# A change to a kernel

A Trainium2 kernel in raw Bass. Each change is traced through the code before it is run; then its result is given, and at the end why.

## The inputs

From the reference program:

~~~python
kernel_name = 'mk_xattn_ffn_d1_seqx_r4_246e97'
~~~

The reference program's inputs, by name, type and shape:

~~~text
x: float32 [2, 1024, 256]
ctx_1024: float32 [2, 77, 256]
L0_xattn_Wq: float32 [256, 256]
L0_xattn_bq: float32 [256]
L0_xattn_Wk: float32 [256, 256]
L0_xattn_bk: float32 [256]
L0_ffn_Wr: float32 [256, 8]
L0_ffn_W1: float32 [8, 256, 1024]
L0_ffn_b1: float32 [8, 1024]
L0_ffn_W2: float32 [8, 1024, 256]
L0_ffn_b2: float32 [8, 256]
~~~

## The kernel

This version passes the check below. Parts that the changes do not touch are left out, as marked.

~~~python
from contextlib import ExitStack
import concourse.bass as bass
from concourse import mybir
ALU = mybir.AluOpType
ACT = mybir.ActivationFunctionType
AXX = mybir.AxisListType.X
F32 = mybir.dt.float32
F16 = mybir.dt.float16
I32 = mybir.dt.int32
P = 128
D = 256
KD = D // P
B, S = 2, 1024
CTX = 77
E, F = 8, 1024
FC = F // P
TOKENS = B * S
TILES = TOKENS // P
TPB = S // P
GT = 4
GROUPS = TILES // GT
SLOTS = (TOKENS + E * (P - 1)) // P
MIN_SLOTS = TOKENS // P
ST = SLOTS + 1
ROW = D + 4
MEAN, RSTD, PMAX = D, D + 1, D + 2
EPS = 1e-5
ATT_SCALE = 1.0 / 32.0
XS = 64.0
WS = 64.0
HS = 16.0
WE = 2 * KD * F
PIECE = 1024
PIECES = E * 4
RING = 6
LATE_RING = 4
FAR = 8192.0
def build(nc, x, ctx, wq, bq, wk, bk, wr, w1, b1, w2, b2, out):
    assert SLOTS >= E and (TOKENS + 1) < FAR
    with ExitStack() as stack:
        def sb(name, shape, dt=F32):
            return stack.enter_context(nc.sbuf_tensor(name, shape, dt))
        def sem(name):
            return stack.enter_context(nc.semaphore(name))
        scratch = nc.dram_tensor("token_rows", [TOKENS + 1, ROW], F32, kind="Internal").ap()
        w1_pair = sb("w1_pair", [P, E * WE], F16)
        w2_pair = sb("w2_pair", [P, E * WE], F16)
        stage = sb("stage", [P, LATE_RING, PIECE])
        b2_rep = sb("b2_rep", [P, E * D])
        b1_T = sb("b1_T", [P, E * FC])
        gathered = sb("gathered", [P, SLOTS * ROW])
        xT = [gathered[:, g * 1024:(g + 1) * 1024].rearrange("p (k n) -> p k n", k=KD) for g in range(GROUPS)]
        probs = gathered[:, 4096:4096 + GT * 80].rearrange("p (j c) -> p j c", j=GT)
        wq_sb = gathered[:, 4416:4928].rearrange("p (k d) -> p k d", k=KD)
# ... lines 55 to 67 left out
        before = sb("before", [P, P], F16)
# ... lines 69 to 107 left out
        place = gathered[:, 4224:4352]
        more = sb("more", [P, E, TILES - 1])
        extra = sb("extra", [P, E])
        last = sb("last", [P, E])
        base = sb("base", [P, E])
        pos = sb("pos", [P, TILES], I32)
        pos_row = sb("pos_row", [P, TILES], I32)
        pos_rowf = sb("pos_rowf", [P, TILES])
        pos_slot = sb("pos_slot", [P, TILES], I32)
        slot_eq = gathered[:, 0:TILES * ST // 2].bitcast(F16).rearrange("p (t s) -> p t s", t=TILES)
        done_e = sb("done_e", [1, ST, E])
        slot_ef = sb("slot_ef", [1, ST])
        slot_w = sb("slot_w", [1, ST], I32)
        slot_b1 = sb("slot_b1", [1, ST], I32)
        slot_b2 = sb("slot_b2", [1, ST], I32)
        empty = sb("empty", [P, ST])
        from_row = sb("from_row", [P, ST], I32)
        to_row = sb("to_row", [P, ST], I32)
        out_sb = [probsT[:, i * D:(i + 1) * D] for i in range(2)]
        y_sb = sb("y_sb", [P, D])
        psum = stack.enter_context(nc.psum_tensor("psum", [P, 8, 512], F32))
        bank = [psum[:, i, :] for i in range(8)]
# ... lines 130 to 134 left out
        ps_total = bank[3][:, 256:384]
        ps_inv = bank[3][:, 384:384 + ST]
        ps_h = [[bank[0], bank[1]], [bank[2], bank[3]]]
        ps_x = [bank[4][:, 0:D], bank[6][:, 0:D]]
        ps_y = [bank[5], bank[7]]
        ctx_in, wk_in, wq_in, small_in, b1_in, b2_in = (sem(n) for n in (
            "ctx_in", "wk_in", "wq_in", "small_in", "b1_in", "b2_in"))
        x_in = [sem(f"x_in{g}") for g in range(GROUPS)]
        piece_in = [sem(f"piece_in{r}") for r in range(RING)]
        rows_out = [sem(f"rows_out{b}") for b in range(B)]
# ... lines 145 to 160 left out
        slot_ready, onehot_ready, onehot_by_pool, inv_ready, index_ready, table_ready = (sem(n) for n in (
            "slot_ready", "onehot_ready", "onehot_by_pool", "inv_ready", "index_ready", "table_ready"))
# ... lines 163 to 174 left out
        def place_of(i):
            if i >= EARLY_PIECES:
                return (i - EARLY_PIECES) % LATE_RING
            if i in POOL_PIECES:
                return LATE_RING + POOL_PIECES.index(i) % (RING - LATE_RING)
            return sum(n not in POOL_PIECES for n in range(i)) % LATE_RING
        def before_in_place(i):
            return max((n for n in range(i) if place_of(n) == place_of(i)), default=None)
        def piece_views(i):
# ... lines 184 to 187 left out
            if kind < 2:
                src = w1[e, kind * P:(kind + 1) * P, :]
                at = e * WE + kind * F
                return src, place, w1_pair[:, at:at + F], w1_pair[:, at + KD * F:at + (KD + 1) * F]
            half = (kind - 2) * (F // 2)
            src = w2[e, half:half + F // 2, :].rearrange("(c p) d -> p c d", p=P)
            at = e * WE + (kind - 2) * 2 * PIECE
            pair = w2_pair[:, at:at + 2 * PIECE].rearrange("p (c t d) -> p c t d", t=2, d=D)
            return src, place.rearrange("p (c d) -> p c d", d=D), pair[:, :, 0, :], pair[:, :, 1, :]
        def wait_split(engine, i):
            if i in POOL_PIECES:
                engine.wait_ge(lo_by_pool, POOL_PIECES.index(i) + 1)
            else:
                engine.wait_ge(lo_by_dve, sum(n not in POOL_PIECES for n in range(i + 1)))
        def wait_lo(engine, i):
            by_pool = sum(1 for n in range(i + 1) if n in POOL_PIECES)
            if by_pool:
                engine.wait_ge(lo_by_pool, by_pool)
            if i + 1 - by_pool:
                engine.wait_ge(lo_by_dve, i + 1 - by_pool)
        STATS = [("x", g) for g in range(GROUPS)] + [("x1", g) for g in range(GROUPS)]
        seq_of = {key: n for n, key in enumerate(STATS)}
        block = stack.enter_context(nc.Block())
        def slot_offsets(table, engine, width):
            _, values = nc.values_load_multi_w_load_instructions(
                table[0:1, 0:ST], engines=[engine], min_val=0, max_val=(E - 1) * width,
                skip_runtime_bounds_check_because="the table is clamped to the last expert where it is written")
            return values[:SLOTS], values[SLOTS]
        def steps_in_use(engine, in_use, step, last_step):
            def from_step(s):
                if s + 1 == SLOTS:
                    last_step(s)
                    return
                with engine.If(in_use > s + 1):
                    step(s)
                    from_step(s + 1)
                with engine.Else():
                    last_step(s)
            for s in range(MIN_SLOTS - 1):
                step(s)
            from_step(MIN_SLOTS - 1)
        @block.sync
        def _(sp):
            def load_x(g):
                b, i = divmod(g, TPB // GT)
                sp.dma_start(rows[:, g * GT:(g + 1) * GT, 0:D], x_v[b, i]).then_inc(x_in[g], 16)
            sp.dma_start(wk_sb, wk.rearrange("(k p) d -> p k d", p=P)).then_inc(wk_in, 16)
            sp.dma_start(ctx_sb[:, :, 0:D], ctx.rearrange("b c d -> c b d")).then_inc(ctx_in, 16)
            sp.dma_start(wq_sb, wq.rearrange("(k p) d -> p k d", p=P)).then_inc(wq_in, 16)
            load_x(0)
            sp.dma_start(wr_sb[:, :, :], wr.rearrange("(k p) e -> p k e", p=P)).then_inc(small_in, 16)
            with nc.allow_non_contiguous_dma(reason="two bias vectors of 256 elements"):
                sp.dma_start(bk_sb[:, :], bk.rearrange("(k p) -> p k", p=P)).then_inc(small_in, 16)
                sp.dma_start(bq_sb[:, :], bq.rearrange("(k p) -> p k", p=P)).then_inc(small_in, 16)
            sp.dma_start(b1_sb, b1.rearrange("e (c p) -> (e c) p", p=P)).then_inc(b1_in, 16)
            def load_piece(i):
                if before_in_place(i) is not None:
                    wait_split(sp, before_in_place(i))
                src, dst, _, _ = piece_views(i)
                sp.dma_start(dst, src).then_inc(piece_in[place_of(i)], 16)
            def store_rows(b):
                sp.wait_ge(rows_ready, b + 1)
                sp.dma_start(rows_v[b], rows[:, b * TPB:(b + 1) * TPB, :]).then_inc(rows_out[b], 16)
            def relay(s):
                sp.wait_ge(got[s % AHEAD], 16 * (s // AHEAD + 1))
                sp.sem_inc(landed, 1)
            for i in range(EARLY_PIECES + LATE_RING):
                load_piece(i)
                if i in LOAD_X_AFTER:
                    load_x(1 + LOAD_X_AFTER.index(i))
                if i == RING:
                    sp.wait_ge(filled, 1)
                    sp.dma_start(scratch[0:1, :], zero_row[:, :]).then_inc(zero_out, 16)
            store_rows(0)
            wait_lo(sp, EARLY_PIECES - 1)
            sp.dma_start(b2_rep[:, :], b2.rearrange("e d -> (e d)").partition_broadcast(P)).then_inc(b2_in, 16)
            store_rows(1)
            for s in range(SLOTS):
                relay(s)
                if AHEAD - 1 <= s < AHEAD - 1 + LATE_PIECES - LATE_RING:
                    load_piece(EARLY_PIECES + LATE_RING + s - (AHEAD - 1))
        @block.gpsimd
        def _(pool):
            pool.memset(zero_row[:, :], 0.0)
            pool.memset(ident[:, :], 0.0)
            pool.memset(before[:, :], 1.0)
            pool.memset(not_first[:, :], 1.0)
            pool.memset(ones16[:, :], 1.0)
            pool.memset(neg_mean, -1.0 / D)
            pool.memset(ones8[:, :], 1.0)
            pool.memset(neg_half[:, :], -0.5).then_inc(filled, 1)
            pool.wait_ge(filled, 1)
            pool.affine_select(out=ident[:, :], in_=ident[:, :], pattern=[[-1, P]], compare_op=ALU.not_equal,
                               fill=1.0, base=0, channel_multiplier=1).then_inc(consts, 1)
            pool.affine_select(out=before[:, :], in_=before[:, :], pattern=[[1, P]], compare_op=ALU.is_gt,
                               fill=0.0, base=0, channel_multiplier=-1)
            nf = not_first[:, :].rearrange("p (e t) -> p e t", e=E)
            pool.affine_select(out=nf, in_=nf, pattern=[[0, E], [1, TILES]], compare_op=ALU.is_gt,
                               fill=0.0, base=0, channel_multiplier=0)
            pool.iota(iota_r[:, :], pattern=[[1, P]], base=0, channel_multiplier=0,
                      allow_small_or_imprecise_dtypes=True)
            pool.iota(iota_s[:, :], pattern=[[1, ST]], base=0, channel_multiplier=0)
            pool.iota(token1[:, :].rearrange("p (b j) -> p b j", b=B), pattern=[[S, B], [1, TPB]], base=1,
                      channel_multiplier=TPB, allow_small_or_imprecise_dtypes=True)
            pool.iota(rev[:, :], pattern=[[-1, E]], base=E, channel_multiplier=0,
                      allow_small_or_imprecise_dtypes=True)
            pool.iota(steps128[:, :], pattern=[[P, TILES - 1]], base=P, channel_multiplier=0,
                      allow_small_or_imprecise_dtypes=True).then_inc(consts, 1)
            pieces = list(POOL_PIECES)
            def split(n):
                for _ in range(min(n, len(pieces))):
                    i = pieces.pop(0)
                    _, st, hi, lo = piece_views(i)
                    pool.wait_ge(piece_hi, i + 1)
                    pool.tensor_tensor(lo, st, hi, ALU.subtract).then_inc(lo_by_pool, 1)
            for n, (_, g) in enumerate(STATS):
                pool.wait_ge(var_ready, n + 1)
                pool.tensor_tensor(rows[:, g * GT:(g + 1) * GT, RSTD], rows[:, g * GT:(g + 1) * GT, RSTD],
                                   neg_half[:, :], ALU.pow).then_inc(rstd_ready, 1)
                split(SPLIT_POOL[n])
            def gather(s):
                pool.indirect_dma_start(
                    out=gathered[:, s * ROW:(s + 1) * ROW], out_offset=None, in_=scratch[:, :],
                    in_offset=bass.IndirectOffsetOnAxis(ap=from_row[:, s:s + 1], axis=0),
                    bounds_check=TOKENS, oob_is_err=False).then_inc(got[s % AHEAD], 16)
            pool.wait_ge(slot_ready, 1)
            for t in range(DVE_ONEHOTS, TILES):
                pool.tensor_scalar(row_onehot[:, t, :], iota_r[:, :], pos_rowf[:, t:t + 1], token1[:, t:t + 1],
                                   ALU.is_equal, ALU.mult).then_inc(onehot_by_pool, 1)
            pool.wait_ge(index_ready, 2)
            pool.wait_ge(zero_out, 16)
            for b in range(B):
                pool.wait_ge(rows_out[b], 16)
            for s in range(AHEAD):
                gather(s)
            pool.wait_ge(table_ready, 1)
            _, (in_use,) = nc.values_load_multi_w_load_instructions(
                slot_b1[0:1, SLOTS:ST], engines=[mybir.EngineType.Pool], min_val=MIN_SLOTS, max_val=SLOTS,
                skip_runtime_bounds_check_because="the number of slots is bounded by the shapes")
            def scatter(s):
                pool.wait_ge(out_ready, s + 1)
                pool.indirect_dma_start(
                    out=out_rows, out_offset=bass.IndirectOffsetOnAxis(ap=to_row[:, s:s + 1], axis=0),
                    in_=out_sb[s % 2], in_offset=None,
                    bounds_check=TOKENS - 1, oob_is_err=False).then_inc(stored[s % 2], 16)
            def step(s):
                for n in range(AHEAD + 2 * s, AHEAD + 2 * s + 2):
                    if n < SLOTS:
                        pool.wait_ge(got[n % AHEAD], 16 * (n // AHEAD))
                        gather(n)
                if s % 2 == 0:
                    split(1)
                scatter(s)
            def last_step(s):
                scatter(s)
                for q in range(2):
                    pool.wait_ge(stored[q], 16 * ((s + 2 - q) // 2))
            steps_in_use(pool, in_use, step, last_step)
        @block.scalar
        def _(act):
            def copy_xT(g):
                act.wait_ge(xT_ready, g + 1)
                for k in range(KD):
                    ins = nc.scalar.copy(xT[g][:, k, :], ps_xT[k][:, :])
                ins.then_inc(xT_copied, 1)
            def split_hi(i):
                _, st, hi, _ = piece_views(i)
                act.wait_ge(piece_in[place_of(i)], 16 * sum(place_of(n) == place_of(i) for n in range(i + 1)))
                if i in POOL_PIECES:
                    nc.scalar.activation(st, st, ACT.Copy, scale=WS).then_inc(piece_scaled, 1)
                    act.wait_ge(piece_scaled, POOL_PIECES.index(i) + 1)
                    nc.scalar.activation(hi, st, ACT.Copy).then_inc(piece_hi, 1)
                else:
                    nc.scalar.activation(hi, st, ACT.Copy, scale=WS).then_inc(piece_hi, 1)
            todo = list(range(EARLY_PIECES))
            def split(n):
                for _ in range(min(n, len(todo))):
                    split_hi(todo.pop(0))
            act.wait_ge(setup_T, 1)
            nc.scalar.copy(wkT[:, 0, :], bank[0][:, 0:D])
            nc.scalar.copy(wkT[:, 1, :], bank[1][:, 0:D])
            for b in range(B):
                nc.scalar.copy(ctxT[:, :, b * CTX:(b + 1) * CTX],
                               bank[2][:, b * 2 * CTX:(b + 1) * 2 * CTX].rearrange("p (k c) -> p k c", k=KD))
            act.wait_ge(setup_T, 2)
            nc.scalar.copy(b1_T[:, :], bank[3][:, 0:E * FC]).then_inc(setup_TC, 1)
            act.wait_ge(setup_k, 1)
            act.wait_ge(small_in, 48)
            for k in range(KD):
                ins = nc.scalar.activation(kT[:, k, :], bank[5][:, k * B * CTX:(k + 1) * B * CTX], ACT.Identity,
                                           bias=bk_sb[:, k:k + 1])
            ins.then_inc(setup_kC, 1)
            copy_xT(0)
            split(SPLIT_ACT[0])
            act.wait_ge(setup_q, 1)
            for k in range(KD):
                nc.scalar.copy(qkT[:, k, :, 0:CTX], bank[7][:, k * B * CTX:(k + 1) * B * CTX]
                               .rearrange("p (b c) -> p b c", b=B))
            nc.scalar.copy(qbias[:, :], bank[6][:, 0:B * CTX]).then_inc(setup_qC, 1)
            act.wait_ge(ctx_wr_ready, 1)
            nc.scalar.copy(ctx_sb[:, :, D:D + E], bank[5][0:CTX, 0:B * E].rearrange("c (b e) -> c b e", e=E)
                           ).then_inc(ctx_wr_copied, 1)
            def exps(g):
                act.wait_ge(nbias_ready, g + 1)
                if g:
                    act.wait_ge(pT_ready, g)
                for j in range(GT):
                    ins = nc.scalar.activation(probs[:, j, 0:CTX], scaled[:, j, :], ACT.Exp,
                                               bias=nbias[:, j:j + 1], scale=ATT_SCALE,
                                               accum_out=ssum[:, g * GT + j:g * GT + j + 1])
                ins.then_inc(exp_ready, 1)
            def copy_pT(g):
                act.wait_ge(pT_ready, g + 1)
                if g:
                    act.wait_ge(att_ready, g)
                nc.scalar.copy(probsT[0:CTX, :], ps_pT[0:CTX, :]).then_inc(pT_copied, 1)
            def logit_exp(b):
                act.wait_ge(ldiff_ready, b + 1)
                nc.scalar.activation(lexp[:, :, :], lscaled[:, :, :], ACT.Exp).then_inc(lexp_ready, 1)
            split(SPLIT_ACT[1])
            for g in range(GROUPS):
                exps(g)
                if g + 1 < GROUPS:
                    copy_xT(g + 1)
                split(SPLIT_ACT[2])
                copy_pT(g)
                split(SPLIT_ACT[3])
                if g == 2:
                    logit_exp(0)
            split(len(todo))
            todo = list(range(EARLY_PIECES, PIECES))
            logit_exp(1)
            def x_high(s):
                q = s % 2
                act.wait_ge(fT_ready, s + 1)
                if s >= 2:
                    act.wait_ge(mm1_ready, 2 * s - 2)
                nc.scalar.activation(x_hi[q], ps_x[q], ACT.Copy, scale=XS).then_inc(xhi_ready, 1)
            def gelus(s, half):
                q = s % 2
                act.wait_ge(mm1_ready, 2 * s + half + 1)
                if s >= 1:
                    act.wait_ge(hlo_ready, 2 * s - 1 + half)
                for c in range(half * 4, half * 4 + 4):
                    ins = nc.scalar.activation(h[:, c * P:(c + 1) * P], ps_h[q][half][:, (c % 4) * P:(c % 4 + 1) * P],
                                               ACT.Gelu, bias=b1_T[:, bass.ds(b1_at[s] + c, 1)],
                                               scale=1.0 / (XS * WS))
                ins.then_inc(gelu_ready, 1)
            act.wait_ge(chosen_ready, 2)
            nc.scalar.activation(nbias[:, 0:1], nbias[:, 1:2], ACT.Gelu)
            act.wait_ge(table_ready, 1)
            b1_at, in_use = slot_offsets(slot_b1, mybir.EngineType.Activation, FC)
            x_high(0)
            x_high(1)
            gelus(0, 0)
            def step(s):
                gelus(s, 1)
                if s + 2 < SLOTS:
                    x_high(s + 2)
                gelus(s + 1, 0)
                split(2 - s % 2)
            steps_in_use(act, in_use, step, lambda s: gelus(s, 1))
        @block.tensor
        def _(pe):
            def mm(o, lhsT, rhs, start, stop):
                return nc.tensor.matmul(o, lhsT, rhs, start=start, stop=stop)
            def transposes(g):
                pe.wait_ge(x_in[g], 16)
                if g:
                    pe.wait_ge(xT_copied, g)
                else:
                    pe.wait_ge(setup_TC, 1)
                for k in range(KD):
                    for j in range(GT):
                        ins = nc.tensor.transpose(ps_xT[k][:, j * P:(j + 1) * P],
                                                  rows[:, g * GT + j, k * P:(k + 1) * P], ident[:, :])
                ins.then_inc(xT_ready, 1)
# ... lines 465 to 476 left out
            pe.wait_ge(b1_in, 16)
            nc.tensor.transpose(bank[3][:, 0:E * FC], b1_sb, ident[0:E * FC, 0:E * FC]).then_inc(setup_T, 1)
            pe.wait_ge(small_in, 48)
            for k in range(KD):
# ... lines 481 to 505 left out
            def scores(g):
                b = g * GT // TPB
                pe.wait_ge(xT_copied, g + 1)
                if g:
                    pe.wait_ge(nbias_ready, g)
                for j in range(GT):
                    for k in range(KD):
                        ins = mm(ps_sc[:, j, 0:CTX + E], xT[g][:, k, j * P:(j + 1) * P], qkT[:, k, b, :],
                                 k == 0, k == KD - 1)
                ins.then_inc(score_ready, 1)
            def probs_T(g):
                pe.wait_ge(probs_ready, g + 1)
                if g:
                    pe.wait_ge(pT_copied, g)
                for j in range(GT):
                    ins = nc.tensor.transpose(ps_pT[0:CTX, j * P:(j + 1) * P], probs[:, j, 0:CTX], ident[:, :])
                ins.then_inc(pT_ready, 1)
            def attend(g):
                b = g * GT // TPB
                pe.wait_ge(pT_copied, g + 1)
                if g:
                    pe.wait_ge(x1_ready, g)
                for j in range(GT):
                    ins = mm(ps_att[:, j, :], probsT[0:CTX, j * P:(j + 1) * P], ctx_sb[:, b, :], True, True)
                ins.then_inc(att_ready, 1)
            pe.wait_ge(setup_qC, 1)
            pe.wait_ge(ctx_wr_copied, 1)
            scores(0)
            transposes(1)
            for g in range(GROUPS):
                if g + 1 < GROUPS:
                    scores(g + 1)
                probs_T(g)
                if g + 2 < GROUPS:
                    transposes(g + 2)
                attend(g)
            pe.wait_ge(chosen_ready, 2)
            pe.wait_ge(consts, 2)
            chosen_all = chosen[:, :, :].rearrange("p e t -> p (e t)")
            mm(ps_rank, before[:, :], chosen_all, True, True)
            mm(ps_total, ones16[:, :], chosen_all, True, True).then_inc(rank_ready, 1)
            pe.wait_ge(slot_ready, 2)
            for t in range(TILES):
                if t < DVE_ONEHOTS:
# ... lines 550 to 554 left out
            def slot_T(s):
                q = s % 2
                pe.wait_ge(xs_ready, s + 1)
                if s >= 2:
                    pe.wait_ge(xlo_ready, s - 1)
                for k in range(KD):
                    ins = nc.tensor.transpose(ps_x[q][:, k * P:(k + 1) * P], xs[q][:, k * P:(k + 1) * P], ident[:, :])
                ins.then_inc(fT_ready, 1)
            def w1_at(at, lo, k, c):
                return w1_pair[:, bass.ds(at + (lo * KD * F + k * F + c * P), P)]
            def w2_at(at, c, n):
                return w2_pair[:, bass.ds(at + c * 2 * D, n * D)]
            def addresses(after, this, c):
                if after is not None:
                    for k in range(KD):
                        for lo in range(2):
                            pe.lower_ap(w1_at(after, lo, k, c), for_matmul_weights=True)
                if this is not None:
                    pe.lower_ap(w2_at(this, c - 1, 2))
            def layer1(s, c):
                q = s % 2
                if c == 0:
                    pe.wait_ge(xlo_ready, s + 1)
                    if s < E:
                        wait_lo(pe, 4 * s + 3)
                if c % 4 == 0 and s >= 2:
                    pe.wait_ge(gelu_ready, 2 * s - 3 + c // 4)
                o = ps_h[q][c // 4][:, (c % 4) * P:(c % 4 + 1) * P]
                terms = [(lo, v, k) for k in range(KD) for lo, v in ((1, x_hi[q]), (0, x_lo[q]), (0, x_hi[q]))]
                for n, (lo, v, k) in enumerate(terms):
                    ins = mm(o, w1_at(w_at[s], lo, k, c), v[:, k * P:(k + 1) * P], n == 0, n == len(terms) - 1)
                if c % 4 == 3:
                    ins.then_inc(mm1_ready, 1)
            def layer2(s, c):
                q, hc = s % 2, slice(c * P, (c + 1) * P)
                if c == 0 and s >= 2:
                    pe.wait_ge(y_ready, s - 1)
                if c % 4 == 0:
                    pe.wait_ge(hlo_ready, 2 * s + c // 4 + 1)
                both = [lambda: mm(ps_y[q][:, :], h_hi[q][:, hc], w2_at(w_at[s], c, 2), c == 0, c == FC - 1),
                        lambda: mm(ps_y[q][:, 0:D], h_lo[q][:, hc], w2_at(w_at[s], c, 1), False, False)]
                for product in (both if c == 0 else both[::-1]):
                    ins = product()
                if c == FC - 1:
                    ins.then_inc(mm2_ready, 1)
            pe.wait_ge(table_ready, 1)
            w_at, in_use = slot_offsets(slot_w, mybir.EngineType.PE, WE)
            slot_T(0)
            slot_T(1)
            for c in range(FC):
                addresses(w_at[0], None, c)
                layer1(0, c)
            def step(s):
                for c in range(FC + 1):
                    addresses(w_at[s + 1] if c < FC else None, w_at[s] if c else None, c)
                    if c < FC:
                        layer1(s + 1, c)
                    if c == 1 and s + 2 < SLOTS:
                        slot_T(s + 2)
                    if c:
                        layer2(s, c - 1)
            def last_step(s):
                for c in range(FC):
                    addresses(None, w_at[s], c + 1)
                    layer2(s, c)
            steps_in_use(pe, in_use, step, last_step)
        @block.vector
        def _(dve):
            steps = [0]
            def link(ins):
                steps[0] += 1
                ins.then_inc(dve_step, 1)
                dve.wait_ge(dve_step, steps[0])
            def split_lo(i):
                _, st, hi, lo = piece_views(i)
                dve.wait_ge(piece_hi, i + 1)
                nc.vector.scalar_tensor_tensor(lo, st, WS, hi, ALU.mult, ALU.subtract
                                               ).then_inc(lo_by_dve, 1)
            todo = [i for i in range(EARLY_PIECES) if i not in POOL_PIECES]
            def split(n):
                for _ in range(min(n, len(todo))):
                    split_lo(todo.pop(0))
            def stats_of(g):
                for j in range(GT):
                    ins = nc.vector.bn_stats(stats[:, j, :], rows[:, g * GT + j, 0:D])
                link(ins)
                for j in range(GT):
                    ins = nc.vector.bn_aggr(rows[:, g * GT + j, MEAN:MEAN + 2], stats[:, j, :])
                link(ins)
                nc.vector.tensor_scalar(rows[:, g * GT:(g + 1) * GT, RSTD], rows[:, g * GT:(g + 1) * GT, RSTD],
                                        EPS, None, ALU.add).then_inc(var_ready, 1)
# ... lines 646 to 660 left out
            def normalise(g):
                dve.wait_ge(exp_ready, g + 1)
                link(nc.vector.reciprocal(rsum[:, :], ssum[:, g * GT:(g + 1) * GT]))
                nc.vector.tensor_tensor(probs[:, :, 0:CTX], probs[:, :, 0:CTX],
                                        rsum[:, :].unsqueeze(2).to_broadcast([P, GT, CTX]), ALU.mult
                                        ).then_inc(probs_ready, 1)
            def add_logits(g):
                dve.wait_ge(att_ready, g + 1)
                tiles = slice(g * GT, (g + 1) * GT)
                nc.vector.tensor_tensor(logits[:, tiles, :], ps_att[:, :, D:D + E], logit_x[:, tiles, :], ALU.add
                                        ).then_inc(logits_ready, 1)
            def add_attention(g):
                dve.wait_ge(xT_ready, g + 1)
                tiles = slice(g * GT, (g + 1) * GT)
                nc.vector.tensor_tensor(rows[:, tiles, 0:D], ps_att[:, :, 0:D], rows[:, tiles, 0:D], ALU.add
                                        ).then_inc(x1_ready, 1)
                dve.wait_ge(x1_ready, g + 1)
            def route(b):
                tiles = slice(b * TPB, (b + 1) * TPB)
                dve.wait_ge(logits_ready, (b + 1) * TPB // GT)
                link(nc.vector.reduce_max(lmax[:, :], logits[:, tiles, :], AXX))
                link(nc.vector.tensor_tensor(ldiff[:, :, :], logits[:, tiles, :],
                                             lmax[:, :].unsqueeze(2).to_broadcast([P, TPB, E]), ALU.subtract))
                link(nc.vector.scalar_tensor_tensor(lrev[:, :, :], ldiff[:, :, :], 0.0,
                                                    rev[:, :].unsqueeze(1).to_broadcast([P, TPB, E]),
                                                    ALU.is_equal, ALU.mult))
                link(nc.vector.reduce_max(lrmax[:, :], lrev[:, :, :], AXX))
                nc.vector.tensor_tensor(chosen[:, :, tiles].rearrange("p e t -> p t e"), lrev[:, :, :],
                                        lrmax[:, :].unsqueeze(2).to_broadcast([P, TPB, E]),
                                        ALU.is_equal).then_inc(chosen_ready, 1)
            def scale_logits(b):
                tiles = slice(b * TPB, (b + 1) * TPB)
                dve.wait_ge(rstd_ready, seq_of["x1", (b + 1) * TPB // GT - 1] + 1)
                if b:
                    dve.wait_ge(lexp_ready, b)
                nc.vector.tensor_tensor(lscaled[:, :, :], ldiff[:, :, :],
                                        rows[:, tiles, RSTD:RSTD + 1].to_broadcast([P, TPB, E]),
                                        ALU.mult).then_inc(ldiff_ready, 1)
            def largest_prob(b):
                tiles = slice(b * TPB, (b + 1) * TPB)
                dve.wait_ge(lexp_ready, b + 1)
                link(nc.vector.reduce_sum(lsum[:, :], lexp[:, :, :], AXX))
                nc.vector.reciprocal(rows[:, tiles, PMAX], lsum[:, :]).then_inc(rows_ready, 1)
# ... lines 704 to 715 left out
            dve.wait_ge(wr_mean_ready, 1)
            link(nc.vector.tensor_tensor(wr_sb[:, :, :], wr_sb[:, :, :],
                                         bank[4][:, 0:E].unsqueeze(1).to_broadcast([P, KD, E]), ALU.add))
            nc.vector.tensor_copy(qkT[:, :, :, CTX:CTX + E], wr_sb[:, :, :].unsqueeze(2).to_broadcast([P, KD, B, E])
                                  ).then_inc(wr_centred, 1)
            for g in range(2):
                dve.wait_ge(x_in[g], 16)
                stats_of(g)
                split(SPLIT_DVE[g])
            for g in range(GROUPS):
                if g == 0:
                    dve.wait_ge(setup_qC, 1)
                scale_scores(g)
                if g + 2 < GROUPS:
                    dve.wait_ge(x_in[g + 2], 16)
                    stats_of(g + 2)
                split(SPLIT_DVE[2])
                normalise(g)
                if g:
                    add_logits(g - 1)
                    add_attention(g - 1)
                    stats_of(g - 1)
                split(SPLIT_DVE[3])
                if g == 2:
                    route(0)
                    scale_logits(0)
                    split(1)
                    largest_prob(0)
            split(len(todo))
            todo = [i for i in range(EARLY_PIECES, PIECES) if i not in POOL_PIECES]
            add_logits(GROUPS - 1)
            route(1)
            add_attention(GROUPS - 1)
            dve.wait_ge(rank_ready, 1)
            link(nc.vector.tensor_tensor_scan(upto[:, :], not_first[:, :], ps_total, 0.0, ALU.mult, ALU.add))
            stats_of(GROUPS - 1)
            counts = upto[:, :].rearrange("p (e t) -> p e t", e=E)[:, :, TILES - 1:TILES]
            link(nc.vector.tensor_tensor(more[:, :, :], counts.to_broadcast([P, E, TILES - 1]),
                                         steps128[:, :].unsqueeze(1).to_broadcast([P, E, TILES - 1]), ALU.is_gt))
            nc.vector.tensor_tensor(place[:, :], upto[:, :], ps_total, ALU.subtract)
            link(nc.vector.reduce_sum(extra[:, :], more[:, :, :], AXX))
            nc.vector.tensor_tensor(place[:, :], place[:, :], ps_rank, ALU.add)
            link(nc.vector.tensor_tensor_scan(last[:, :], ones8[:, :], extra[:, :], 0.0, ALU.add, ALU.add))
            scale_logits(1)
            link(nc.vector.scalar_tensor_tensor(base[:, :], last[:, :], -1.0, extra[:, :], ALU.add, ALU.subtract))
            place3 = place[:, :].rearrange("p (e t) -> p e t", e=E)
            link(nc.vector.scalar_tensor_tensor(place3, base[:, :].unsqueeze(2).to_broadcast([P, E, TILES]), float(P),
                                                place3, ALU.mult, ALU.add))
            link(nc.vector.tensor_tensor(place3, place3, chosen[:, :, :], ALU.mult))
            with nc.allow_low_precision(reason="a sum of integers below 2^24, one of them not zero"):
                link(nc.vector.reduce_sum(pos[:, :], place3.rearrange("p e t -> p t e"), AXX))
            largest_prob(1)
            link(nc.vector.tensor_scalar(pos_row[:, :], pos[:, :], P - 1, None, ALU.bitwise_and))
            nc.vector.tensor_copy(pos_rowf[:, :], pos_row[:, :]).then_inc(slot_ready, 1)
            link(nc.vector.tensor_scalar(pos_slot[:, :], pos[:, :], P.bit_length() - 1, None, ALU.logical_shift_right))
            nc.vector.tensor_tensor(slot_eq[:, :, :], iota_s[:, :].unsqueeze(1).to_broadcast([P, TILES, ST]),
                                    pos_slot[:, :].unsqueeze(2).to_broadcast([P, TILES, ST]), ALU.is_equal
                                    ).then_inc(slot_ready, 1)
            for t in range(DVE_ONEHOTS):
                nc.vector.tensor_scalar(row_onehot[:, t, :], iota_r[:, :], pos_rowf[:, t:t + 1], token1[:, t:t + 1],
                                        ALU.is_equal, ALU.mult).then_inc(onehot_ready, 1)
            link(nc.vector.tensor_tensor(done_e[:, :, :], last[0:1, :].unsqueeze(1).to_broadcast([1, ST, E]),
                                         iota_s[0:1, :].unsqueeze(2).to_broadcast([1, ST, E]), ALU.is_le))
            link(nc.vector.reduce_sum(slot_ef[:, :], done_e[:, :, :], AXX))
            for table, width in ((slot_w, WE), (slot_b1, FC), (slot_b2, D)):
                nc.vector.tensor_scalar(table[:, 0:SLOTS], slot_ef[:, 0:SLOTS], float(E - 1), float(width),
                                        ALU.min, ALU.mult)
                ins = nc.vector.tensor_copy(table[:, SLOTS:ST], last[0:1, E - 1:E])
            ins.then_inc(table_ready, 1)
            dve.wait_ge(inv_ready, 1)
            nc.vector.tensor_copy(from_row[:, :], ps_inv).then_inc(index_ready, 1)
            link(nc.vector.tensor_scalar(empty[:, :], ps_inv, 0.0, FAR, ALU.is_equal, ALU.mult))
            nc.vector.scalar_tensor_tensor(to_row[:, :], ps_inv, -1.0, empty[:, :], ALU.add, ALU.add
                                           ).then_inc(index_ready, 1)
            def col(s, c, n=1):
                return gathered[:, s * ROW + c:s * ROW + c + n]
            def slot_norm(s):
                dve.wait_ge(landed, s + 1)
                if s >= 2:
                    dve.wait_ge(fT_ready, s - 1)
                nc.vector.tensor_scalar(xs[s % 2], col(s, 0, D), col(s, MEAN), col(s, RSTD),
                                        ALU.subtract, ALU.mult).then_inc(xs_ready, 1)
            def x_low(s):
                dve.wait_ge(xhi_ready, s + 1)
                nc.vector.scalar_tensor_tensor(x_lo[s % 2], ps_x[s % 2], XS, x_hi[s % 2], ALU.mult, ALU.subtract
                                               ).then_inc(xlo_ready, 1)
            def h_split(s, half):
                q, part = s % 2, slice(half * F // 2, (half + 1) * F // 2)
                dve.wait_ge(gelu_ready, 2 * s + half + 1)
                if s >= 2:
                    dve.wait_ge(mm2_ready, s - 1)
                nc.vector.tensor_scalar(h_hi[q][:, part], h[:, part], HS, None, ALU.mult).then_inc(hhi_ready, 1)
                dve.wait_ge(hhi_ready, 2 * s + half + 1)
                nc.vector.scalar_tensor_tensor(h_lo[q][:, part], h[:, part], HS, h_hi[q][:, part],
                                               ALU.mult, ALU.subtract).then_inc(hlo_ready, 1)
            def finish(s):
                q = s % 2
                if s >= 1:
                    dve.wait_ge(out_ready, s)
                dve.wait_ge(mm2_ready, s + 1)
                nc.vector.scalar_tensor_tensor(y_sb[:, :], ps_y[q][:, 0:D], 1.0 / (HS * WS),
                                               b2_rep[:, bass.ds(b2_at[s], D)], ALU.mult, ALU.add).then_inc(y_half, 1)
                dve.wait_ge(y_half, s + 1)
                nc.vector.scalar_tensor_tensor(y_sb[:, :], ps_y[q][:, D:2 * D], 1.0 / (HS * WS), y_sb[:, :],
                                               ALU.mult, ALU.add).then_inc(y_ready, 1)
                dve.wait_ge(y_ready, s + 1)
                if s >= 2:
                    dve.wait_ge(stored[q], 16 * (s // 2))
                nc.vector.scalar_tensor_tensor(out_sb[q], y_sb[:, :], col(s, PMAX), col(s, 0, D),
                                               ALU.mult, ALU.add).then_inc(out_ready, 1)
            dve.wait_ge(b2_in, 16)
            dve.wait_ge(table_ready, 1)
            b2_at, in_use = slot_offsets(slot_b2, mybir.EngineType.DVE, D)
            slot_norm(0)
            slot_norm(1)
            x_low(0)
            x_low(1)
            slot_norm(2)
            h_split(0, 0)
            def step(s):
                h_split(s, 1)
                if s + 2 < SLOTS:
                    x_low(s + 2)
                if s >= 1:
                    finish(s - 1)
                h_split(s + 1, 0)
                split(1)
                if s + 3 < SLOTS:
                    slot_norm(s + 3)
            def last_step(s):
                h_split(s, 1)
                finish(s - 1)
                finish(s)
            steps_in_use(dve, in_use, step, last_step)
POOL_PIECES = (2, 6, 10, 14, 18, 22, 24, 27, 30)
SPLIT_POOL = (0, 1, 1, 1, 1, 1, 1, 0)
LATE_PIECES = 9
EARLY_PIECES = PIECES - LATE_PIECES
SPLIT_ACT = (1, 5, 3, 2)
SPLIT_DVE = (1, 2, 2, 2)
LOAD_X_AFTER = (1, 2, 3)
DVE_ONEHOTS = 12
AHEAD = 4
_INS = ["x", "ctx_1024", "L0_xattn_Wq", "L0_xattn_bq", "L0_xattn_Wk", "L0_xattn_bk", "L0_ffn_Wr", "L0_ffn_W1",
        "L0_ffn_b1", "L0_ffn_W2", "L0_ffn_b2"]
def kernel(**inputs):
    import numpy as _np
    import concourse.bacc as _bacc
    from concourse import mybir as _mybir
    from concourse.bass_utils import run_bass_kernel_spmd as _run
    nc = _bacc.Bacc("TRN2", target_bir_lowering=False, num_devices=1)
    arrays, args = {}, []
    for name in _INS:
        a = _np.ascontiguousarray(inputs[name])
        arrays[f"in_{name}_dram"] = a
        args.append(nc.dram_tensor(f"in_{name}_dram", a.shape, _mybir.dt.from_np(a.dtype), kind="ExternalInput").ap())
    args.append(nc.dram_tensor("out_0_dram", (B, S, D), F32, kind="ExternalOutput").ap())
    build(nc, *args)
    r = _run(nc, [arrays], core_ids=[0])
    return r.results[0]["out_0_dram"]
~~~

## The check

Each version is built for the chip and then run in the instruction-level simulator with its race detector on. The run must end, and the outputs must be finite and agree with the reference within bounds. A version can fail by a data race, a semaphore race, a deadlock, NaN or inf, wrong values, a read of memory that it has not written, or a refusal by the build. The simulator fills memory that was never written with NaN and refuses most reads of bytes that still belong to an earlier tile.

## Change 1, to the kernel above

~~~diff
--- before.py
+++ after.py
@@ -21,7 +21,8 @@
 GROUPS = TILES // GT
 SLOTS = (TOKENS + E * (P - 1)) // P
 MIN_SLOTS = TOKENS // P
-ST = SLOTS + 1
+IN_USE, IN_TIME = SLOTS, SLOTS + 1
+ST = SLOTS + 2
 ROW = D + 4
 MEAN, RSTD, PMAX = D, D + 1, D + 2
 EPS = 1e-5
@@ -117,6 +118,9 @@
         slot_eq = gathered[:, 0:TILES * ST // 2].bitcast(F16).rearrange("p (t s) -> p t s", t=TILES)
         done_e = sb("done_e", [1, ST, E])
         slot_ef = sb("slot_ef", [1, ST])
+        late_first = sb("late_first", [1, len(LATE_FIRST)])
+        late_ok = sb("late_ok", [1, len(LATE_FIRST)])
+        in_time_f = sb("in_time_f", [1, 1])
         slot_w = sb("slot_w", [1, ST], I32)
         slot_b1 = sb("slot_b1", [1, ST], I32)
         slot_b2 = sb("slot_b2", [1, ST], I32)
@@ -212,7 +216,7 @@
             _, values = nc.values_load_multi_w_load_instructions(
                 table[0:1, 0:ST], engines=[engine], min_val=0, max_val=(E - 1) * width,
                 skip_runtime_bounds_check_because="the table is clamped to the last expert where it is written")
-            return values[:SLOTS], values[SLOTS]
+            return values[:SLOTS], values[IN_USE], values[IN_TIME]
         def steps_in_use(engine, in_use, step, last_step):
             def from_step(s):
                 if s + 1 == SLOTS:
@@ -262,10 +266,23 @@
             wait_lo(sp, EARLY_PIECES - 1)
             sp.dma_start(b2_rep[:, :], b2.rearrange("e d -> (e d)").partition_broadcast(P)).then_inc(b2_in, 16)
             store_rows(1)
-            for s in range(SLOTS):
+            for s in range(AHEAD):
                 relay(s)
-                if AHEAD - 1 <= s < AHEAD - 1 + LATE_PIECES - LATE_RING:
-                    load_piece(EARLY_PIECES + LATE_RING + s - (AHEAD - 1))
+            more = range(EARLY_PIECES + LATE_RING, PIECES)
+            sp.wait_ge(table_ready, 1)
+            _, (in_time,) = nc.values_load_multi_w_load_instructions(
+                slot_b1[0:1, IN_TIME:ST], engines=[mybir.EngineType.SP], min_val=0, max_val=len(LATE_FIRST),
+                skip_runtime_bounds_check_because="it counts the late experts")
+            with sp.If(in_time > len(LATE_FIRST) - 1):
+                for s in range(AHEAD, SLOTS):
+                    if s - AHEAD < len(more):
+                        load_piece(more[s - AHEAD])
+                    relay(s)
+            with sp.Else():
+                for i in more:
+                    load_piece(i)
+                for s in range(AHEAD, SLOTS):
+                    relay(s)
         @block.gpsimd
         def _(pool):
             pool.memset(zero_row[:, :], 0.0)
@@ -289,6 +306,8 @@
             pool.iota(iota_s[:, :], pattern=[[1, ST]], base=0, channel_multiplier=0)
             pool.iota(token1[:, :].rearrange("p (b j) -> p b j", b=B), pattern=[[S, B], [1, TPB]], base=1,
                       channel_multiplier=TPB, allow_small_or_imprecise_dtypes=True)
+            pool.iota(late_first[:, :], pattern=[[4, len(LATE_FIRST)]], base=LATE_FIRST[0], channel_multiplier=0,
+                      allow_small_or_imprecise_dtypes=True)
             pool.iota(rev[:, :], pattern=[[-1, E]], base=E, channel_multiplier=0,
                       allow_small_or_imprecise_dtypes=True)
             pool.iota(steps128[:, :], pattern=[[P, TILES - 1]], base=P, channel_multiplier=0,
@@ -322,7 +341,7 @@
                 gather(s)
             pool.wait_ge(table_ready, 1)
             _, (in_use,) = nc.values_load_multi_w_load_instructions(
-                slot_b1[0:1, SLOTS:ST], engines=[mybir.EngineType.Pool], min_val=MIN_SLOTS, max_val=SLOTS,
+                slot_b1[0:1, IN_USE:IN_USE + 1], engines=[mybir.EngineType.Pool], min_val=MIN_SLOTS, max_val=SLOTS,
                 skip_runtime_bounds_check_because="the number of slots is bounded by the shapes")
             def scatter(s):
                 pool.wait_ge(out_ready, s + 1)
@@ -335,8 +354,6 @@
                     if n < SLOTS:
                         pool.wait_ge(got[n % AHEAD], 16 * (n // AHEAD))
                         gather(n)
-                if s % 2 == 0:
-                    split(1)
                 scatter(s)
             def last_step(s):
                 scatter(s)
@@ -405,17 +422,17 @@
                 act.wait_ge(ldiff_ready, b + 1)
                 nc.scalar.activation(lexp[:, :, :], lscaled[:, :, :], ACT.Exp).then_inc(lexp_ready, 1)
             split(SPLIT_ACT[1])
+            copy_xT(1)
             for g in range(GROUPS):
                 exps(g)
-                if g + 1 < GROUPS:
-                    copy_xT(g + 1)
+                if g + 2 < GROUPS:
+                    copy_xT(g + 2)
+                if g == GROUPS - 1:
+                    logit_exp(0)
                 split(SPLIT_ACT[2])
                 copy_pT(g)
                 split(SPLIT_ACT[3])
-                if g == 2:
-                    logit_exp(0)
             split(len(todo))
-            todo = list(range(EARLY_PIECES, PIECES))
             logit_exp(1)
             def x_high(s):
                 q = s % 2
@@ -436,7 +453,7 @@
             act.wait_ge(chosen_ready, 2)
             nc.scalar.activation(nbias[:, 0:1], nbias[:, 1:2], ACT.Gelu)
             act.wait_ge(table_ready, 1)
-            b1_at, in_use = slot_offsets(slot_b1, mybir.EngineType.Activation, FC)
+            b1_at, in_use, in_time = slot_offsets(slot_b1, mybir.EngineType.Activation, FC)
             x_high(0)
             x_high(1)
             gelus(0, 0)
@@ -445,8 +462,16 @@
                 if s + 2 < SLOTS:
                     x_high(s + 2)
                 gelus(s + 1, 0)
-                split(2 - s % 2)
-            steps_in_use(act, in_use, step, lambda s: gelus(s, 1))
+            def step_and_split(s):
+                step(s)
+                if EARLY_PIECES + s < PIECES:
+                    split_hi(EARLY_PIECES + s)
+            with act.If(in_time > len(LATE_FIRST) - 1):
+                steps_in_use(act, in_use, step_and_split, lambda s: gelus(s, 1))
+            with act.Else():
+                for i in range(EARLY_PIECES, PIECES):
+                    split_hi(i)
+                steps_in_use(act, in_use, step, lambda s: gelus(s, 1))
         @block.tensor
         def _(pe):
             def mm(o, lhsT, rhs, start, stop):
@@ -532,12 +557,13 @@
             pe.wait_ge(ctx_wr_copied, 1)
             scores(0)
             transposes(1)
+            transposes(2)
             for g in range(GROUPS):
                 if g + 1 < GROUPS:
                     scores(g + 1)
                 probs_T(g)
-                if g + 2 < GROUPS:
-                    transposes(g + 2)
+                if g + 3 < GROUPS:
+                    transposes(g + 3)
                 attend(g)
             pe.wait_ge(chosen_ready, 2)
             pe.wait_ge(consts, 2)
@@ -575,8 +601,10 @@
                 q = s % 2
                 if c == 0:
                     pe.wait_ge(xlo_ready, s + 1)
-                    if s < E:
-                        wait_lo(pe, 4 * s + 3)
+                    if s == 0:
+                        wait_lo(pe, EARLY_PIECES - 1)
+                    if s in LATE_FIRST:
+                        wait_split(pe, EARLY_PIECES + 4 * LATE_FIRST.index(s) + 3)
                 if c % 4 == 0 and s >= 2:
                     pe.wait_ge(gelu_ready, 2 * s - 3 + c // 4)
                 o = ps_h[q][c // 4][:, (c % 4) * P:(c % 4 + 1) * P]
@@ -598,7 +626,7 @@
                 if c == FC - 1:
                     ins.then_inc(mm2_ready, 1)
             pe.wait_ge(table_ready, 1)
-            w_at, in_use = slot_offsets(slot_w, mybir.EngineType.PE, WE)
+            w_at, in_use, _ = slot_offsets(slot_w, mybir.EngineType.PE, WE)
             slot_T(0)
             slot_T(1)
             for c in range(FC):
@@ -739,10 +767,9 @@
                 if g == 2:
                     route(0)
                     scale_logits(0)
-                    split(1)
+                if g == GROUPS - 1:
                     largest_prob(0)
             split(len(todo))
-            todo = [i for i in range(EARLY_PIECES, PIECES) if i not in POOL_PIECES]
             add_logits(GROUPS - 1)
             route(1)
             add_attention(GROUPS - 1)
@@ -776,11 +803,15 @@
                                         ALU.is_equal, ALU.mult).then_inc(onehot_ready, 1)
             link(nc.vector.tensor_tensor(done_e[:, :, :], last[0:1, :].unsqueeze(1).to_broadcast([1, ST, E]),
                                          iota_s[0:1, :].unsqueeze(2).to_broadcast([1, ST, E]), ALU.is_le))
+            link(nc.vector.tensor_tensor(late_ok[:, :], last[0:1, E - 1 - len(LATE_FIRST):E - 1], late_first[:, :],
+                                         ALU.is_ge))
+            nc.vector.reduce_sum(in_time_f[:, :], late_ok[:, :], AXX)
             link(nc.vector.reduce_sum(slot_ef[:, :], done_e[:, :, :], AXX))
             for table, width in ((slot_w, WE), (slot_b1, FC), (slot_b2, D)):
                 nc.vector.tensor_scalar(table[:, 0:SLOTS], slot_ef[:, 0:SLOTS], float(E - 1), float(width),
                                         ALU.min, ALU.mult)
-                ins = nc.vector.tensor_copy(table[:, SLOTS:ST], last[0:1, E - 1:E])
+                nc.vector.tensor_copy(table[:, IN_USE:IN_USE + 1], last[0:1, E - 1:E])
+                ins = nc.vector.tensor_copy(table[:, IN_TIME:ST], in_time_f[:, :])
             ins.then_inc(table_ready, 1)
             dve.wait_ge(inv_ready, 1)
             nc.vector.tensor_copy(from_row[:, :], ps_inv).then_inc(index_ready, 1)
@@ -825,34 +856,41 @@
                                                ALU.mult, ALU.add).then_inc(out_ready, 1)
             dve.wait_ge(b2_in, 16)
             dve.wait_ge(table_ready, 1)
-            b2_at, in_use = slot_offsets(slot_b2, mybir.EngineType.DVE, D)
+            b2_at, in_use, in_time = slot_offsets(slot_b2, mybir.EngineType.DVE, D)
             slot_norm(0)
             slot_norm(1)
             x_low(0)
             x_low(1)
             slot_norm(2)
             h_split(0, 0)
-            def step(s):
+            def step(s, late=False):
                 h_split(s, 1)
                 if s + 2 < SLOTS:
                     x_low(s + 2)
                 if s >= 1:
                     finish(s - 1)
                 h_split(s + 1, 0)
-                split(1)
+                if late and EARLY_PIECES + s < PIECES:
+                    split_lo(EARLY_PIECES + s)
                 if s + 3 < SLOTS:
                     slot_norm(s + 3)
             def last_step(s):
                 h_split(s, 1)
                 finish(s - 1)
                 finish(s)
-            steps_in_use(dve, in_use, step, last_step)
-POOL_PIECES = (2, 6, 10, 14, 18, 22, 24, 27, 30)
-SPLIT_POOL = (0, 1, 1, 1, 1, 1, 1, 0)
-LATE_PIECES = 9
+            with dve.If(in_time > len(LATE_FIRST) - 1):
+                steps_in_use(dve, in_use, lambda s: step(s, late=True), last_step)
+            with dve.Else():
+                for i in range(EARLY_PIECES, PIECES):
+                    split_lo(i)
+                steps_in_use(dve, in_use, step, last_step)
+POOL_PIECES = (3, 8, 13, 18)
+SPLIT_POOL = (0, 0, 1, 1, 1, 1, 0, 0)
+LATE_FIRST = (5, 9, 13)
+LATE_PIECES = 4 * len(LATE_FIRST)
 EARLY_PIECES = PIECES - LATE_PIECES
-SPLIT_ACT = (1, 5, 3, 2)
-SPLIT_DVE = (1, 2, 2, 2)
+SPLIT_ACT = (1, 5, 2, 2)
+SPLIT_DVE = (1, 1, 2, 2)
 LOAD_X_AFTER = (1, 2, 3)
 DVE_ONEHOTS = 12
 AHEAD = 4
~~~

### Trace

1. Hunks in diff order.
 - `IN_USE, IN_TIME = SLOTS, SLOTS + 1`, `ST = SLOTS + 2`: SLOTS = 3064 // 128 = 23, so ST goes 24 to 25. This resizes `slot_eq`, `done_e`, `slot_ef`, the tables, `empty`, the row indices and `ps_inv`.
 - Three [1, n] F32 tiles: `late_first`, `late_ok`, `in_time_f`.
 - `slot_offsets` returns three things.
 - SP: four relays, then `table_ready`, a register load and an If/Else around loads of pieces 24 to 31 and relays 4 to 22.
 - Pool: a new iota, the `in_use` load now sliced `IN_USE:IN_USE + 1`, `split(1)` gone from `step`.
 - ACT: `copy_xT` one group earlier, `logit_exp(0)` at g = 3, late splits under If/Else.
 - PE: `transposes` one group earlier; new weight waits at slots 0, 5, 9, 13.
 - DVE: `largest_prob(0)` at g = 3, the in-time count, table columns 23 and 24, late splits under If/Else.
 - Constants: 4 Pool pieces, LATE_PIECES 12, EARLY_PIECES 20.

2. Resized views. `slot_eq` takes 16*25//2 = 200 fp32 columns, which bitcast to 400 = 16*25 halves, so the rearrange divides. `ps_inv` is bank 3 columns 384 to 408, within 512. `place` at 4224 is clear of column 200. Whether something in the left-out allocations sits at gathered column 192 cannot be read. Growth in SBUF is a few hundred bytes, and the total cannot be formed.

3. Ring. The early non-Pool pieces are 0,1,2,4,5,6,7,9,10,11,12,14,15,16,17,19, which is 16 of them, at places index % 4. Pool pieces 3, 8, 13, 18 use places 4, 5, 4, 5. Late pieces use (i-20)%4. `before_in_place(20)` is 15 (index 12), for which `wait_split` wants `lo_by_dve` >= 13. ACT for piece 20 wants 16*5 = 80 on `piece_in[0]`: four early pieces plus one. All Pool pieces are early, and SPLIT_POOL sums to 4, so removing `split(1)` from the Pool `step` drops nothing.

4. Early schedule: can ACT, DVE, SP and PE lock?
 - ACT splits 0, then 1 to 5. Piece 5 reuses place 0 and needs DVE split 0, made after `stats_of(0)`: available.
 - `copy_xT(1)` needs `transposes(1)`, issued after `scores(0)`; `transposes(2)` then needs `xT_copied` 2: available without `exps(0)`.
 - g = 0: `scores(1)` needs `nbias_ready` 1. ACT `exps(0)`, `copy_xT(2)`, splits 6 and 7. Piece 7 needs DVE split 2, made before `normalise(0)`. `probs_T(0)` follows, `transposes(3)` waits for `xT_copied` 3 (already on the way), then `attend(0)`.
 - g = 1: ACT does `copy_xT(3)`, 10, 11, `copy_pT(1)`, 12, 13. DVE splits 7, 9, later 10, 11. Piece 13 needs Pool split 3, made after `var_ready` 3: met by `stats_of(2)`.
 - g = 2: DVE 12, 14, then 15, 16. The latter need `piece_hi` 17, made after `copy_pT(2)`, which needs `probs_ready` 3 from the same DVE trip, earlier.
 - g = 3: DVE 17, 19 need `piece_hi` 20. ACT reaches 18, 19 after `exps(3)` and `logit_exp(0)`; `ldiff_ready` 1 came in trip 2. Piece 18 needs Pool split 8 and piece 19 needs DVE split 14: both done.
 No cycle in the printed lines.

5. `largest_prob(0)` at g = 3 waits `lexp_ready` 1, which `logit_exp(0)` gives before `copy_pT(3)`. `ldiff` is rewritten only by `route(1)`, after `scale_logits(0)`; `lscaled` by `scale_logits(1)`, which waits `lexp_ready` 1; `lexp` by `logit_exp(1)`, which waits `ldiff_ready` 2, after `largest_prob(0)`'s linked sum. Whether `lscaled` or `lexp` shares bytes with a score buffer is in the left-out allocations and is not guessed.

6. Does `transposes(2)` overwrite PSUM still being copied? It waits `xT_copied` 2. `transposes(3)` waits 3. `xT[2]` is columns 2048 to 3071, clear of `probs` at 4096 and `wq_sb` at 4416. The in-place write in `add_attention(g)` still waits `xT_ready` g+1. Closed.

7. `late_first`: the Pool iota precedes the one that raises `consts` to 2. PE waits `consts` 2 before the ranks and DVE waits `rank_ready`, so the DVE read is ordered. Values: 5, 9, 13. `last[0:1, 4:7]` is experts 4, 5, 6. `last` is state = 1 + state + extra, the end slot of each expert, with each expert having at least one slot. So the test says that expert 5 starts at slot >= 5, expert 6 at >= 9, expert 7 at >= 13.

8. `nc.vector.reduce_sum(in_time_f...)` carries no link. Is it finished before the table copy reads it? The Trainium skill's Vector engine page warns that back-to-back dependent operations read stale data without a semaphore or an intervening operation. Here `link(nc.vector.reduce_sum(slot_ef...))` stands between them and is waited for; the queue is FIFO, and a later completion follows the earlier one. `late_ok` is linked. F32 outputs raise no low-precision question.

9. Tables: columns 0 to 22 offsets, 23 `in_use`, 24 `in_time`, all three tables filled before `table_ready`, carried by the last copy. SP, Pool, ACT, PE and DVE each wait `table_ready`. The Pool reads column 23 alone, SP column 24 alone; SP's maximum is 3. All engines see the same `in_time`, so SP, ACT and DVE take the same branch. SP's local `more` lives in its own function and does not hide the DVE's tile.

10. In-time branch. DVE step s splits 20+s, ACT likewise. SP before relay 4+s loads 24+s, needing split 20+s of DVE step s. `slot_norm(s+4)`, which needs relay 4+s, runs in DVE step s+1. Trip 0: load 24 needs split 20, whose ACT half follows `gelus(1,0)`, which needs only slots 0 to 2: available, and `slot_norm(3)` needs `landed` 4, raised before the If. Trip 7: load 31 needs split 27 of step 7, relay 11 feeds step 8. Gathers 4+2s and 5+2s are issued in Pool step s, ahead of need.
 PE: `layer1(5)` in PE step 4 waits for split 23, made in DVE step 3. Slot 9: 27, step 7. Slot 13: 31, step 11. Steps 0 to 14 are unconditional, so the last late split (s = 11) always happens.

11. Other branch. ACT and DVE split 20 to 31 before step 0; SP loads 24 to 31 with no relay between. Before that DVE needs `landed` 3, and four relays precede the If. No cycle: load 24 needs split 20, and so on in order.
 Suspicion: slot 6 may be expert 6, but slot 5's PE wait covers only piece 23. `layer1(6)` waits `xlo_ready` 7, given by `x_low(6)` in DVE step 4, issued after `split_lo(31)` on the same queue. The Trainium skill's PSUM page calls VectorE queues strict FIFO, with engine-attached updates on completion; moreover `h_split` self-waits on `hhi_ready` lie between. ACT's high halves precede through `piece_hi`. Closed. Expert index never exceeds the slot index, so slots 1 to 4 read early experts, covered by `wait_lo(pe, 19)`.

12. `b2_rep` load waits `wait_lo(sp, 19)`: 4 Pool splits and 16 DVE splits, so whichever staging places 4 and 5 are, their users are finished.

13. Registers: one more value on each of three or four engines; nothing shown indicates a limit reached. Nested Ifs under an If double code only.

14. Weighing: no fault found in the printed lines. The riskiest new access is PE's read of late weights in the out-of-time branch, closed by `pe.wait_ge(xlo_ready, s + 1)` behind the up-front `split_lo(i)`. What remains open is left-out aliasing and register budget. The forecast is a pass.

Verdict before the run: it passes the check (chance of passing: 80 in 100).

### Result

The version passed the check.

## Why change 1 passed

A near version deadlocked:

~~~text
DeadlockException: Deadlock detected!
simulate(): machine quiescent with 23 timeline(s) still parked — deadlock:
  core 0 I-106: parked on SemWait { wait: SyncWait { sync_type: semaphore, id: 133, ant_name: Some("lo_by_dve"), wait_mode: sem_ge_imm, wait_value: Some(16), wait_reg: None }, receive_overhead_ns: 0 }
  core 0 I-11177: parked on SemWait { wait: SyncWait { sync_type: semaphore, id: 132, ant_name: Some("piece_hi"), wait_mode: sem_ge_imm, wait_value: Some(20), wait_reg: None }, receive_overhead_ns: 7 }
[cut]
~~~

From that version to this one:

~~~diff
--- before.py
+++ after.py
@@ -890,5 +890,5 @@
 LATE_PIECES = 4 * len(LATE_FIRST)
 EARLY_PIECES = PIECES - LATE_PIECES
-SPLIT_ACT = (1, 4, 2, 2)
+SPLIT_ACT = (1, 5, 2, 2)
 SPLIT_DVE = (1, 1, 2, 2)
 LOAD_X_AFTER = (1, 2, 3)
~~~

The tightest place is trip 3 of the attention loop. With `SPLIT_DVE = (1, 1, 2, 2)`, the vector queue reaches `split_lo(19)` in `split(SPLIT_DVE[2])`, before `normalise(3)`. It waits for `piece_hi` 20, which ACT's `split_hi(19)` raises.

With `SPLIT_ACT = (1, 5, 2, 2)`, ACT splits 1 + 5 + 3*4 = 18 pieces before trip 3. Its first `split` there covers 18 and 19, ahead of `copy_pT(3)`, so the wait is met.

With `(1, 4, 2, 2)`, 17 pieces precede trip 3. The first `split` covers 17 and 18, and 19 falls after `copy_pT(3)`. That copy needs `pT_ready` 4, hence `probs_ready` 4 from `normalise(3)`, which is behind the blocked `split_lo(19)`: a cycle.

The message agrees: I-11177 is parked on `piece_hi` 20, likely the vector engine's wait. I-106 is parked on `lo_by_dve` 16, which fits SP in `load_piece(23)`: piece 23 reuses the place of piece 19, the last of the 16 early pieces that DVE splits, and `wait_lo(sp, EARLY_PIECES - 1)` comes only later on SP. The message names neither engine.

The deciding rule comes from the code: a piece that DVE splits before `normalise(g)` must be split by ACT before `copy_pT(g)`.

On a chip. No chip run of this version is shown, and a pass in the simulator leaves that open.

The trace in hindsight. Step 4 decided it: "ACT reaches 18, 19 after `exps(3)` and `logit_exp(0)`" places piece 19 ahead of `copy_pT(3)`. It did not spell out that `normalise(3)` stands behind the wait, nor that a single fewer early split closes a cycle. 

Steps 2, 5 and 12 rested partly on left-out allocations or staging lines, and step 13 on an unseen register limit. The run settles, for the simulator, the aliasing and build doubts; a branch of the `in_time` test that the inputs did not take stays not run.

To carry over. When per-trip quotas of split work change on two in-order queues, list the item each queue has reached at every trip, and check that an item the consumer waits for before its handshake is produced before the producer's wait on that handshake.
